# A change to a kernel

A Trainium2 kernel in raw Bass. Each change is traced through the code before it is run; then its result is given, and at the end why.

## The inputs

The reference program's inputs, by name, type and shape:

~~~text
L0_attn_x: float32 [16, 256, 256]
L0_attn_w_q: float32 [256, 256]
L0_attn_b_q: float32 [256]
L0_attn_w_k: float32 [256, 256]
L0_attn_b_k: float32 [256]
L0_attn_w_v: float32 [256, 256]
L0_attn_b_v: float32 [256]
L0_attn_w_g: float32 [256, 256]
L0_attn_b_g: float32 [256]
L0_attn_w_o: float32 [256, 256]
L0_attn_b_o: float32 [256]
L0_attn_gn_weight: float32 [256]
L0_attn_gn_bias: float32 [256]
L0_ffn_router_w: float32 [8, 256]
L0_ffn_gate_up_proj: float32 [8, 256, 1024]
L0_ffn_down_proj: float32 [8, 512, 256]
L0_ffn_shared_gate_w: float32 [256, 512]
L0_ffn_shared_up_w: float32 [256, 512]
L0_ffn_shared_down_w: float32 [512, 256]
~~~

## The kernel

This version passes the check below. Parts that the changes do not touch are left out, as marked.

~~~python
from contextlib import ExitStack
import numpy as np
import concourse.bass as bass
from concourse import mybir
F32 = mybir.dt.float32
F32R = mybir.dt.float32r
I32 = mybir.dt.int32
ALU = mybir.AluOpType
ACT = mybir.ActivationFunctionType
X = mybir.AxisListType.X
P = 128
SEQS, SEQ, D = 16, 256, 256
HEADS = 8
HD = D // HEADS
HALF = HD // 2
PAIRS = SEQS // 2
TOK = 2 * SEQ
TILES = TOK // P
NTILE = SEQS * SEQ // P
KT = D // P
EXPERTS, FF = 8, 512
FT = FF // P
SLOTS = NTILE + EXPERTS - 1
TOKENS = SEQS * SEQ
EARLY = NTILE - TILES - (EXPERTS - 1)
ROWS = 5
BLANKS = 7
OUTS = 4
TURNS = 8
RESTS = 3
LAST = SLOTS - 1
HALF_FF = FF // 2
PARTED = {3: (0, 1), 4: (2, 3), 5: (4, 5), 6: (6, 7)}
SEATS = (EXPERTS - 1) * TOKENS + SLOTS * P
SEAT = 3
EPS = 1e-5
N_IN = 8
ROUTE = 13
PASSES = ((0, 0), (0, 1), (1, 0))
def build(nc, x, w_q, b_q, w_k, b_k, w_v, b_v, w_g, b_g, w_o, b_o, gn_w, gn_b, router_w,
          gate_up, down, sh_gate, sh_up, sh_down, x_t, rotation, squares, token_seats, free_seats, out):
    ctx = ExitStack()
    with ctx:
        def scratch(name, shape, dt=F32):
            return nc.dram_tensor(name, shape, dt, kind="Internal").ap()
        def f32(ap):
            return ap.bitcast(F32)
        def tensors(stack):
            return lambda name, shape, dt=F32: stack.enter_context(nc.sbuf_tensor(name, shape, dt))
# ... lines 50 to 56 left out
        before = sb("before", [P, P], F32R)
# ... lines 58 to 189 left out
        duo = [ctx.enter_context(nc.psum_tensor(f"duo{i}", [P, 2, 512], F32)) for i in range(4)]
        def sim_duo(a, j):
            return (duo[0], duo[1], duo[3])[j % 3] if a == PAIRS - 1 else duo[j % 2]
        def sim_ring(a):
            return 3 if a == PAIRS - 1 else 2
        def q_k_bank(t, s):
            if t == 0:
                return duo[3 - s // 2][:, s % 2, :]
            if t == 2:
                return duo[2 + s // 2][:, s % 2, :]
            return duo[3][:, s % 2, :]
        def gate_bank(t, k):
            if t == 0:
                return duo[3][:, k, :]
            return duo[2][:, 1, :] if t == 1 else duo[1][:, k, :]
        def x1_duo(f):
            return duo[3] if f == PAIRS - 1 else duo[2]
        def x1T_duo(f):
            return duo[0] if f == PAIRS - 2 else x1_duo(f)
        def xT_of(t):
            return x1T if t == 1 else xT
        def new(name):
            return ctx.enter_context(nc.semaphore(name))
        class sig:
# ... lines 214 to 268 left out
            x1T_ps = new("x1T_ps")
            x1T_hi = new("x1T_hi")
            x1T_lo = new("x1T_lo")
            gu_ps = new("gu_ps")
            sact_ok = new("sact_ok")
# ... lines 274 to 287 left out
            free_out = new("free_out")
            route = new("route")
            counts_ok = new("counts_ok")
            hot_ok = new("hot_ok")
# ... lines 292 to 330 left out
        def at(value):
            return max(value, 0)
        def has(i):
            return 0 <= i < PAIRS
        def x1_of(p):
            return x1_last if p == PAIRS - 1 else x1
        def in_parts(a):
            return 1 <= a < PAIRS - 1
        def h_parts(f):
            return 0 <= f < PAIRS - 2
        def hT_lo(j):
            return (hT_lo1, hT_lo2)[j // 2][:, j % 2, :]
        def is_slot(s):
            return 0 <= s < SLOTS
        def tile_rows(dram, t, q):
            return dram.rearrange("(t q p) d -> t p q d", q=q, p=P)[t]
        def seat_wait(eng, s):
            eng.wait_ge(sig.seat_in[s % TURNS], 16 * (s // TURNS + 1))
        def rows_wait(eng, s):
            eng.wait_ge(sig.xz_in[s % ROWS], 16 * (s // ROWS + 1))
        def landed(eng, s):
            eng.wait_ge(sig.out_done[s % 2], 16 * (s // 2 + 1))
        def one(t):
            return slice(t, t + 1) if isinstance(t, int) else bass.ds(t, 1)
        def spread(vector, n=D):
            return bass.AP(vector.tensor, 0, [[0, P], [1, n]])
        def over(ap, n):
            return bass.AP(ap.tensor, ap.offset, [list(ap.ap[0]), [0, n], *[list(a) for a in ap.ap[1:]]])
        def each(ap, n):
            return bass.AP(ap.tensor, ap.offset, [*[list(a) for a in ap.ap], [0, n]])
        last_hi = xsT[:, :, :, :].rearrange("p h k n -> p (h k) n")
        last_lo = dn_rest[:, (LAST - 2 + 2) % RESTS, 0:FF].rearrange("p (f n) -> p f n", f=FT)
        def last_gu(part):
            return duo[(LAST + part) % 2]
        def last_turned(part):
            bank = duo[3][:, 1, 0:HALF_FF] if part else duo[2][:, 0, 0:HALF_FF]
            return bank.rearrange("p (f n) -> p f n", f=FT // 2)
# ... lines 368 to 374 left out
            def rot_part(s):
                f = 4 * (s % 2) + 2 * (s // 2)
                sp.dma_start(rot[:, f:f + 2, :], rotation.rearrange("p (f n) -> p f n", f=8)[:, f:f + 2, :])\
                    .then_inc(sig.rot_in[s], 16)
# ... lines 379 to 407 left out
            def gate_up_in(e):
                sp.dma_start(w_gu[:, e, :, :], gate_up[e].rearrange("(k p) n -> p k n", p=P))\
                    .then_inc(sig.egu_in[e], 16)
# ... lines 411 to 452 left out
            def sums_out(p):
                sp.wait_ge(sig.zs_ok, 2 * (p + 1))
                sp.dma_start(tile_rows(xz_d[0:TOKENS, D:2 * D], p, TILES), zs[:, :, :]).then_inc(sig.zs_out, 16)
            def down_raw_in(e):
                sp.wait_ge(sig.dn_low_ok, e)
                sp.dma_start(dn_raw[:, :].rearrange("p (k n) -> p k n", k=FT), down[e].rearrange("(k p) n -> p k n", p=P))\
                    .then_inc(sig.dn_raw_in, 16)
            def down_parts_out(e):
                rows = slice(P * e, P * (e + 1))
                sp.wait_ge(sig.dn_low_ok, e + 1)
                sp.dma_start(dn_hi_d[rows, :], f32(dn_top[:, :])).then_inc(sig.dn_top_out, 16)
                sp.dma_start(dn_lo_d[rows, :], f32(dn_low[:, :])).then_inc(sig.dn_low_out, 16)
            def down_in(e):
                sp.dma_start(f32(w_dn[:, e, :, :]).rearrange("p f d -> p (f d)"), dn_hi_d[P * e:P * (e + 1), :])\
                    .then_inc(sig.edn_in, 16)
            def rest_in(s):
                if s >= RESTS:
                    sp.wait_ge(sig.ed_ps, s - RESTS + 1)
                e = sp.value_load(slot_ei[0:1, one(s)], min_val=0, max_val=EXPERTS - 1)
                sp.dma_start(f32(dn_rest[:, (s + 2) % RESTS, :]), dn_lo_d[bass.ds(e * P, P), :])\
                    .then_inc(sig.rest_in[s % RESTS], 16)
            for t in range(PAIRS + 2):
                step(t)
            def seat_load(s):
                if s >= TURNS:
                    seat_wait(sp, s - TURNS)
                row = sp.value_load(slot_ri[0:1, one(s)], min_val=0, max_val=SEATS - P)
                sp.dma_start(seat[:, s, :], seat_d[bass.ds(row, P), :]).then_inc(sig.seat_in[s % TURNS], 16)
# ... lines 481 to 514 left out
        def _(act):
            def k_rows(w):
                return w.rearrange("(k p) n -> p k n", p=P)
# ... lines 518 to 539 left out
            def off_diagonal(a, j):
                act.wait_ge(sig.s_ps, 8 * a + j + 1)
                act.wait_ge(sig.av_ps, at(4 * a + j // 2 - 1))
                nc.scalar.activation(sims[:, j % 4, :, 1, :], sim_duo(a, j)[:, :, P:2 * P], ACT.Copy)\
                    .then_inc(sig.s_off, 1)
            def ret_copy(a, g):
                act.wait_ge(sig.av_ps, 4 * a + 2 * g + 2)
                act.wait_ge(sig.var_ok, 2 * a)
                nc.scalar.activation(retT[:, g, :], duo[2][:, g, :], ACT.Copy).then_inc(sig.retT_ok, 1)
            def squared(a):
                for i in range(2):
                    act.wait_ge(sig.rn_ps, a + 1)
                    nc.scalar.activation(retT[:, i, :], duo[3][:, i, :], ACT.Square, scale=float(HD) ** -0.5)\
                        .then_inc(sig.sq_ok, 1)
            def x1_hi(f):
                for k in range(KT):
                    act.wait_ge(sig.x1T_ps, KT * f + k + 1)
                    act.wait_ge(sig.gu_ps, 2 * FT * f)
                    act.wait_ge(sig.lgT_ps, f)
                    if f == 0:
                        act.wait_ge(sig.g_ps, KT * 2)
                        act.wait_ge(sig.qk_ps, 4 * 2)
                    nc.scalar.activation(x1T[:, 0, k, :], x1T_duo(f)[:, k, :], ACT.Copy).then_inc(sig.x1T_hi, 1)
            def gate_act(t, parts=range(KT)):
                for k in parts:
# ... lines 565 to 569 left out
            def logits_copy(f):
                act.wait_ge(sig.lgT_ps, f + 1)
                act.wait_ge(sig.lg_ps, f)
                nc.scalar.activation(lgT[:, :], x1_duo(f)[0:2 * EXPERTS, 0, :], ACT.Copy).then_inc(sig.lgT_ok, 1)
            def shared_act(f, j):
                act.wait_ge(sig.gu_ps, 2 * FT * f + 2 * j + 1)
                act.wait_ge(sig.h_ok, at(FT * f + j - 1))
                act.wait_ge(sig.h_rest, at(min(FT * f + j - 1, FT * (PAIRS - 2))))
                nc.scalar.activation(s_act[:, j % 2, :], duo[j % 2][:, 0, :], ACT.Silu).then_inc(sig.sact_ok, 1)
            def h_high(f, j):
                if h_parts(f):
                    act.wait_ge(sig.h_ok, FT * f + j + 1)
                    act.wait_ge(sig.dn_ps, 2 * f)
                    nc.scalar.activation(hT_hi[:, j, :], s_act[:, j % 2, :], ACT.Copy).then_inc(sig.h_top, 1)
# ... lines 584 to 590 left out
            def y_top(a):
                for k in range(KT):
                    act.wait_ge(sig.yT_ok, KT * a + k + 1)
                    nc.scalar.activation(yT_hi[:, k, :], yT[:, k, :], ACT.Copy).then_inc(sig.yT_top, 1)
# ... lines 595 to 619 left out
            def down_top(e):
                act.wait_ge(sig.dn_raw_in, 16 * (e + 1))
                if e:
                    act.wait_ge(sig.dn_top_out, 16 * e)
                    act.wait_ge(sig.dn_low_ok, e)
                nc.scalar.activation(dn_top[:, :], dn_raw[:, :], ACT.Copy).then_inc(sig.dn_top_ok, 1)
# ... lines 626 to 716 left out
            def rows_hi(s):
                if is_slot(s):
                    act.wait_ge(sig.xsT_ps, at(s + 1))
                    act.wait_ge(sig.eg_ps, at(2 * s))
                    nc.scalar.activation(xsT[:, 0, :, :], duo[3][:, 0, 0:D].rearrange("p (k n) -> p k n", k=KT),
                                         ACT.Copy).then_inc(sig.xsT_hi, 1)
# ... lines 723 to 746 left out
        def _(pool):
# ... lines 748 to 753 left out
            def turn(t, g):
                pool.wait_ge(sig.swap_ok, 2 * t + g + 1)
                pool.wait_ge(sig.prod_ok, 4 * t + 2 * g + 2)
                nc.gpsimd.tensor_tensor(turned[:, g, :, :], turned[:, g, :, :], swapped[:, g, :, :], ALU.add)\
                    .then_inc(sig.turned_ok, 1)
            def second_x_lo():
                for k in range(KT):
                    pool.wait_ge(sig.xT_hi, KT + k + 1)
                    nc.gpsimd.tensor_tensor(xT_of(1)[:, 1, k, :], x_in[:, k, :], f32(xT_of(1)[:, 0, k, :]), ALU.subtract)\
                        .then_inc(sig.xT_lo, 1)
# ... lines 764 to 772 left out
            def residual(a):
                pool.wait_ge(sig.c_in, 16 * 4)
                pool.wait_ge(sig.xres_in, 16 * (a + 1))
                nc.gpsimd.tensor_tensor(x_res[:, :, :], x_res[:, :, :], over(bias_o[:, :], TILES),
                                        ALU.add).then_inc(sig.xb_ok, 1)
# ... lines 778 to 788 left out
            def expert_rest(e, n):
                pool.wait_ge(sig.ew_hi, n)
                nc.gpsimd.tensor_tensor(w_gu[:, e, :, :].bitcast(F32R), w_gu[:, e, :, :], f32(w_gu_hi[:, e, :, :]),
                                        ALU.subtract).then_inc(sig.ew_lo2, 1)
            def shared_down_rest():
                pool.wait_ge(sig.wsd_hi, 1)
                nc.gpsimd.tensor_tensor(wsd_s[:, 1, :, :], wsd[:, :, :], f32(wsd_s[:, 0, :, :]), ALU.subtract)\
                    .then_inc(sig.wsd_lo, 1)
            def down_rest(e):
                pool.wait_ge(sig.dn_top_ok, e + 1)
                if e:
                    pool.wait_ge(sig.dn_low_out, 16 * e)
                nc.gpsimd.tensor_tensor(dn_low[:, :], dn_raw[:, :], f32(dn_top[:, :]), ALU.subtract)\
                    .then_inc(sig.dn_low_ok, 1)
            def seat_scores(p):
# ... lines 804 to 806 left out
                nc.gpsimd.tensor_copy(stage[:, :, 0:2], seats[:, TILES * p:TILES * p + TILES, 0:2])\
                    .then_inc(sig.ids_ok, 1)
                pool.wait_ge(sig.route, ROUTE * p + 2)
                nc.gpsimd.tensor_tensor(powed[:, :], inv_e[:, :], top[:, :], ALU.pow).then_inc(sig.pow_ok, 1)
                pool.wait_ge(sig.pow_ok, p + 1)
# ... lines 812 to 822 left out
            def take_seats(p):
                seat_scores(p)
                for q in range(TILES):
                    seat_scatter(p, q)
# ... lines 827 to 868 left out
            def scatter(s):
                pool.wait_ge(sig.of_ok, s + 1)
                if s > 1:
                    landed(pool, s - 2)
                pool.indirect_dma_start(out, bass.IndirectOffsetOnAxis(ap=seat[:, s, 1:2], axis=0),
                                        of[:, s % OUTS, :], None).then_inc(sig.out_done[s % 2], 16)
# ... lines 875 to 903 left out
        def _(dve):
            def x_lo(t):
                for k in range(KT):
                    dve.wait_ge(sig.xT_hi, KT * t + k + 1)
                    nc.vector.tensor_tensor(xT_of(t)[:, 1, k, :], x_in[:, k, :], f32(xT_of(t)[:, 0, k, :]), ALU.subtract)\
                        .then_inc(sig.xT_lo, 1)
# ... lines 910 to 923 left out
            def swap(t, g):
                dve.wait_ge(sig.prod_ok, 4 * t + 2 * g + 2)
                dve.wait_ge(sig.turned_ok, at(2 * (t - 1) + g + 1))
                nc.vector.stream_shuffle(swapped[:, g, :, :], cross[:, g, :, :],
                                         [(i + HALF) % HD for i in range(HD)]).then_inc(sig.swap_ok, 1)
# ... lines 929 to 935 left out
            def v_biased(t):
                for i in range(2):
                    dve.wait_ge(sig.v_ps, 2 * t + i + 1)
                    dve.wait_ge(sig.av_ps, 4 * t)
                    nc.vector.tensor_tensor(v[:, 2 * i:2 * i + 2, :], duo[0][:, i, :].rearrange("p (q n) -> p q n", q=2),
                                            over(bias_v[:, :], 2), ALU.add).then_inc(sig.v_ok, 1)
            def x1_lo(f):
                for k in range(KT):
                    dve.wait_ge(sig.x1T_hi, KT * f + k + 1)
                    nc.vector.tensor_tensor(x1T[:, 1, k, :], x1T_duo(f)[:, k, :], f32(x1T[:, 0, k, :]), ALU.subtract)\
                        .then_inc(sig.x1T_lo, 1)
            def variance(a):
                for i in range(2):
# ... lines 949 to 964 left out
            def gated(a):
                for k in range(KT):
                    dve.wait_ge(sig.yT_n, KT * a + k + 1)
                    dve.wait_ge(sig.gate_ok, KT * a + k + 1)
                    nc.vector.tensor_tensor(yT[:, k, :], yT[:, k, :], gateT[:, a % 2, k, :], ALU.mult)\
                        .then_inc(sig.yT_ok, 1)
            def y_rest(a):
                for k in range(KT):
                    dve.wait_ge(sig.yT_top, KT * (a - 1) + k + 1)
                    nc.vector.tensor_tensor(yT_lo[:, k, :], yT[:, k, :], f32(yT_hi[:, k, :]), ALU.subtract)\
                        .then_inc(sig.yT_rest, 1)
            def shared_product(f, j):
                dve.wait_ge(sig.gu_ps, 2 * FT * f + 2 * j + 2)
                dve.wait_ge(sig.sact_ok, FT * f + j + 1)
                dve.wait_ge(sig.dn_ps, 2 * f)
                to = s_act[:, j % 2, :] if h_parts(f) else hT[:, j, :]
                nc.vector.tensor_tensor(to, duo[j % 2][:, 1, :], s_act[:, j % 2, :], ALU.mult)\
                    .then_inc(sig.h_ok, 1)
            def h_low(f, j):
                if h_parts(f):
                    dve.wait_ge(sig.h_top, FT * f + j + 1)
                    nc.vector.tensor_tensor(hT_lo(j), s_act[:, j % 2, :], f32(hT_hi[:, j, :]), ALU.subtract)\
                        .then_inc(sig.h_rest, 1)
            def shared_sum(p, i):
                dve.wait_ge(sig.dn_ps, 2 * p + i + 1)
                dve.wait_ge(sig.x1_ok, TILES * (p + 1))
                dve.wait_ge(sig.zs_out, 16 * p)
                nc.vector.tensor_tensor(
                    zs[:, 2 * i:2 * i + 2, :], duo[2][:, i, :].rearrange("p (q n) -> p q n", q=2),
                    x1_of(p)[:, 2 * i:2 * i + 2, :], ALU.add)\
                    .then_inc(sig.zs_ok, 1)
            def output_sum(a, halves=range(2)):
                for i in halves:
                    dve.wait_ge(sig.o_ps, 2 * a + i + 1)
                    dve.wait_ge(sig.xb_ok, a + 1)
                    nc.vector.tensor_tensor(
                        x_res[:, 2 * i:2 * i + 2, :], duo[3][:, i, :].rearrange("p (q n) -> p q n", q=2),
                        x_res[:, 2 * i:2 * i + 2, :], ALU.add)\
                        .then_inc(sig.z_ok, 1)
            def statistics(p, tiles=range(TILES)):
                for q in tiles:
                    dve.wait_ge(sig.z_ok, 2 * p + q // 2 + 1)
                    nc.vector.bn_stats(stats[:, q, :], x_res[:, q, :]).then_inc(sig.st_ok, 1)
            def moments(p):
                for q in range(TILES):
                    dve.wait_ge(sig.st_ok, TILES * p + q + 1)
                    dve.wait_ge(sig.nm_ok, p)
                    nc.vector.bn_aggr(mv[:, q, :], stats[:, q, :]).then_inc(sig.mv_ok, 1)
            def expert_lo(e, n):
                dve.wait_ge(sig.ew_hi, n)
                nc.vector.tensor_tensor(w_gu[:, e, :, :].bitcast(F32R), w_gu[:, e, :, :], f32(w_gu_hi[:, e, :, :]),
                                        ALU.subtract).then_inc(sig.ew_lo, 1)
            def shared_weights_lo():
                dve.wait_ge(sig.w_hi, 5)
                nc.vector.tensor_tensor(wsgu[:, :, 1, :, :], raw_gu[:, :, :, :], f32(wsgu[:, :, 0, :, :]), ALU.subtract)\
                    .then_inc(sig.w_lo, 1)
            def later_weights_lo():
                dve.wait_ge(sig.w_hi, 7)
                nc.vector.tensor_tensor(wr[:, :, 1, :], raw_r[:, :, :], f32(wr[:, :, 0, :]), ALU.subtract)\
                    .then_inc(sig.w_lo, 1)
                nc.vector.tensor_tensor(wo_s[:, 1, :, :], wo[:, :, :], f32(wo_s[:, 0, :, :]), ALU.subtract)\
                    .then_inc(sig.w_lo, 1)
            def last_products(f):
                shared_product(f, 0)
                shared_product(f, 1)
                expert_lo(3, 5)
                for j in range(2, FT):
                    shared_product(f, j)
                expert_lo(4, 6)
                expert_lo(7, 8)
            def counted(first_, add):
                nc.vector.tensor_tensor(count[:, :], start[:, TILES, :], region[:, :], ALU.subtract).then_inc(sig.plan, 1)
                dve.wait_ge(sig.plan, first_ + 1)
                nc.vector.tensor_scalar(count_up[:, :], count[:, :], float(add), None, ALU.add).then_inc(sig.plan, 1)
                dve.wait_ge(sig.plan, first_ + 2)
                nc.vector.tensor_scalar(slots_i[:, :], count_up[:, :], 7, None, ALU.logical_shift_right)\
                    .then_inc(sig.plan, 1)
                dve.wait_ge(sig.plan, first_ + 3)
                nc.vector.tensor_copy(slots_f[:, :], slots_i[:, :]).then_inc(sig.plan, 1)
                dve.wait_ge(sig.plan, first_ + 4)
            def plan_early():
                dve.wait_ge(sig.route, ROUTE * (PAIRS - 1))
                nc.vector.memset(zero[:, :], 0.0).then_inc(sig.plan, 1)
                counted(1, 0)
                nc.vector.tensor_tensor_scan(early_end[:, :], slots_f[:, :], zero[:, :], 0.0, ALU.add, ALU.add)\
                    .then_inc(sig.plan, 1)
                nc.vector.tensor_scalar(skip[:, :], slots_f[:, :], -float(P), float(TOKENS), ALU.mult, ALU.add)\
                    .then_inc(sig.plan, 1)
                dve.wait_ge(sig.plan, 7)
                nc.vector.tensor_tensor(passed[:, :, :], each(slot_no[:, 0:EARLY], EXPERTS - 1),
                                        over(early_end[:, 0:EXPERTS - 1], EARLY), ALU.is_ge).then_inc(sig.plan, 1)
                dve.wait_ge(sig.plan, 8)
                nc.vector.tensor_tensor(skipped[:, :, :], passed[:, :, :], over(skip[:, 0:EXPERTS - 1], EARLY), ALU.mult)\
                    .then_inc(sig.plan, 1)
                nc.vector.tensor_reduce(slot_e[:, 0:EARLY], passed[:, :, :], X, ALU.add).then_inc(sig.plan, 1)
                dve.wait_ge(sig.plan, 9)
                nc.vector.tensor_reduce(slot_r[:, 0:EARLY], skipped[:, :, :], X, ALU.add).then_inc(sig.plan, 1)
                dve.wait_ge(sig.plan, 11)
                nc.vector.scalar_tensor_tensor(out=slot_row[:, 0:EARLY], in0=slot_no[:, 0:EARLY], scalar=float(P),
                                               in1=slot_r[:, 0:EARLY], op0=ALU.mult, op1=ALU.add).then_inc(sig.plan, 1)
                nc.vector.tensor_copy(slot_ei[:, 0:EARLY], slot_e[:, 0:EARLY]).then_inc(sig.plan_ok, 1)
                dve.wait_ge(sig.plan, 12)
                nc.vector.tensor_copy(slot_ri[:, 0:EARLY], slot_row[:, 0:EARLY]).then_inc(sig.plan_ok, 1)
            def plan_counts():
                dve.wait_ge(sig.route, ROUTE * PAIRS)
                counted(12, P - 1)
                nc.vector.tensor_scalar(early_end[:, :], early_end[:, :], float(EARLY), None, ALU.min).then_inc(sig.plan, 1)
                dve.wait_ge(sig.plan, 17)
                nc.vector.tensor_copy(early_n[:, 0:1], early_end[:, 0:1]).then_inc(sig.plan, 1)
                nc.vector.tensor_tensor(early_n[:, 1:EXPERTS], early_end[:, 1:EXPERTS], early_end[:, 0:EXPERTS - 1],
                                        ALU.subtract).then_inc(sig.plan, 1)
                dve.wait_ge(sig.plan, 19)
                nc.vector.tensor_tensor(count[:, :], slots_f[:, :], early_n[:, :], ALU.subtract).then_inc(sig.plan, 1)
                nc.vector.tensor_tensor(skip[:, 0:EXPERTS - 1], early_n[:, 1:EXPERTS], slots_f[:, 0:EXPERTS - 1],
                                        ALU.subtract).then_inc(sig.plan, 1)
                dve.wait_ge(sig.plan, 21)
                nc.vector.tensor_tensor_scan(slot_end[:, :], count[:, :], zero[:, :], 0.0, ALU.add, ALU.add)\
                    .then_inc(sig.plan, 1)
            def plan_late():
                late = SLOTS - EARLY
                dve.wait_ge(sig.plan, 22)
                nc.vector.tensor_tensor(passed[:, 0:late, :], each(slot_no[:, 0:late], EXPERTS - 1),
                                        over(slot_end[:, 0:EXPERTS - 1], late), ALU.is_ge).then_inc(sig.plan, 1)
                nc.vector.tensor_scalar(skip[:, 0:EXPERTS - 1], skip[:, 0:EXPERTS - 1], float(P), float(TOKENS),
                                        ALU.mult, ALU.add).then_inc(sig.plan, 1)
                dve.wait_ge(sig.plan, 24)
                nc.vector.tensor_tensor(skipped[:, 0:late, :], passed[:, 0:late, :], over(skip[:, 0:EXPERTS - 1], late),
                                        ALU.mult).then_inc(sig.plan, 1)
                nc.vector.tensor_reduce(slot_e[:, EARLY:SLOTS], passed[:, 0:late, :], X, ALU.add).then_inc(sig.plan, 1)
                nc.vector.tensor_scalar(slot_row[:, EARLY:SLOTS], slot_no[:, 0:late], early_n[:, 0:1], float(P),
                                        ALU.add, ALU.mult).then_inc(sig.plan, 1)
                dve.wait_ge(sig.plan, 25)
                nc.vector.tensor_reduce(slot_r[:, EARLY:SLOTS], skipped[:, 0:late, :], X, ALU.add).then_inc(sig.plan, 1)
                dve.wait_ge(sig.plan, 28)
                nc.vector.tensor_copy(slot_ei[:, EARLY:SLOTS], slot_e[:, EARLY:SLOTS]).then_inc(sig.plan_ok, 1)
                nc.vector.tensor_tensor(slot_row[:, EARLY:SLOTS], slot_row[:, EARLY:SLOTS], slot_r[:, EARLY:SLOTS], ALU.add)\
                    .then_inc(sig.plan, 1)
                dve.wait_ge(sig.plan, 29)
                nc.vector.tensor_copy(slot_ri[:, EARLY:SLOTS], slot_row[:, EARLY:SLOTS]).then_inc(sig.plan_ok, 1)
            def choose(p):
                dve.wait_ge(sig.lg_ps, p + 1)
                dve.wait_ge(sig.r_in, 16 * N_IN)
                parts = x1_duo(p)[:, 1, 0:2 * TILES * EXPERTS].rearrange("p (q h e) -> p q h e", h=2, e=EXPERTS)
                nc.vector.tensor_reduce(logits[:, :, :], parts.rearrange("p q h e -> p q e h"), X, ALU.add)\
                    .then_inc(sig.route, 1)
                dve.wait_ge(sig.route, at(ROUTE * p + 1))
                dve.wait_ge(sig.pow_ok, at(p))
                nc.vector.tensor_reduce(top[:, :], logits[:, :, :], X, ALU.max).then_inc(sig.route, 1)
                dve.wait_ge(sig.route, at(ROUTE * p + 2))
                nc.vector.tensor_tensor(hot[:, :, :], logits[:, :, :], each(top[:, :], EXPERTS), ALU.is_equal)\
                    .then_inc(sig.route, 1)
                dve.wait_ge(sig.route, at(ROUTE * p + 3))
                nc.vector.tensor_tensor(ranked[:, :, :], f32(hot[:, :, :]), over(priority[:, :], TILES), ALU.mult)\
                    .then_inc(sig.route, 1)
                dve.wait_ge(sig.route, at(ROUTE * p + 4))
                nc.vector.tensor_reduce(first_of[:, :], ranked[:, :, :], X, ALU.max).then_inc(sig.route, 1)
                dve.wait_ge(sig.route, at(ROUTE * p + 5))
                nc.vector.tensor_tensor(hot[:, :, :], ranked[:, :, :], each(first_of[:, :], EXPERTS), ALU.is_equal)\
                    .then_inc(sig.hot_ok, 1)
            def go_on(p):
                dve.wait_ge(sig.route, at(ROUTE * p))
                nc.vector.tensor_copy(start[:, 0, :], start[:, TILES, :]).then_inc(sig.route, 1)
            def find_seats(p):
                dve.wait_ge(sig.rank_ps, at(p + 1))
                totals = x1_duo(p)[:, 1, 3 * TILES * EXPERTS:4 * TILES * EXPERTS].rearrange("p (q e) -> p q e", e=EXPERTS)
                ranks = x1_duo(p)[:, 1, 2 * TILES * EXPERTS:3 * TILES * EXPERTS].rearrange("p (q e) -> p q e", e=EXPERTS)
                for q in range(TILES):
                    dve.wait_ge(sig.route, at(ROUTE * p + 6 + q))
                    nc.vector.tensor_tensor(start[:, q + 1, :], start[:, q, :], totals[:, q, :], ALU.add)\
                        .then_inc(sig.route, 1)
                dve.wait_ge(sig.route, at(ROUTE * p + 10))
                nc.vector.tensor_tensor(spot[:, :, :], ranks, start[:, 0:TILES, :], ALU.add).then_inc(sig.route, 1)
                dve.wait_ge(sig.route, at(ROUTE * p + 11))
                dve.wait_ge(sig.hot_ok, at(p + 1))
                nc.vector.tensor_tensor(spot[:, :, :], spot[:, :, :], f32(hot[:, :, :]), ALU.mult).then_inc(sig.route, 1)
                dve.wait_ge(sig.route, at(ROUTE * p + 12))
                nc.vector.tensor_reduce(place[:, :], spot[:, :, :], X, ALU.add).then_inc(sig.route, 1)
                dve.wait_ge(sig.route, at(ROUTE * p + 13))
                dve.wait_ge(sig.scat, at(16 * TILES * p))
                nc.vector.tensor_copy(place_i[:, :], place[:, :]).then_inc(sig.place_ok, 1)
            nc.vector.memset(y[:, 0:2, :], 0.0).then_inc(sig.blank_ok, 1)
            x_lo(0)
            dve.wait_ge(sig.wqk_in, 16 * 2)
            for g in range(2):
                cols = slice(P * g, P * (g + 1))
                dve.wait_ge(sig.w_hi, g + 1)
                nc.vector.tensor_tensor(wqk[:, :, 1, :, cols], raw_qk[:, :, :, cols], f32(wqk[:, :, 0, :, cols]),
                                        ALU.subtract).then_inc(sig.w_lo, 1)
            def rest_of_vg(n, cols):
                dve.wait_ge(sig.w_hi, n)
                nc.vector.tensor_tensor(wvg[:, 1, :, cols], raw_vg[:, :, cols], f32(wvg[:, 0, :, cols]), ALU.subtract)\
                    .then_inc(sig.w_lo, 1)
            dve.wait_ge(sig.first_in, 16 * 2)
            products(0, 0)
            dve.wait_ge(sig.wv_in, 16)
            dve.wait_ge(sig.bias_in, 16)
            v_heads = raw_vg[:, :, 0:D].rearrange("p k (h d) -> p k h d", d=HD)
            b_heads = bias_v[:, :].rearrange("p (h d) -> p h d", d=HD)
            nc.vector.tensor_reduce(mean_v[:, :, :], v_heads, X, ALU.add).then_inc(sig.center, 1)
            nc.vector.tensor_reduce(mean_b[:, :], b_heads, X, ALU.add).then_inc(sig.center, 1)
            dve.wait_ge(sig.center, 2)
            for k in range(KT):
                nc.vector.scalar_tensor_tensor(out=v_heads[:, k], in0=each(mean_v[:, k, :], HD), scalar=-1.0 / HD,
                                               in1=v_heads[:, k], op0=ALU.mult, op1=ALU.add).then_inc(sig.center, 1)
            products(0, 1)
            rest_of_vg(3, slice(0, D))
            nc.vector.scalar_tensor_tensor(out=b_heads, in0=each(mean_b[:, :], HD), scalar=-1.0 / HD,
                                           in1=b_heads, op0=ALU.mult, op1=ALU.add).then_inc(sig.center, 1)
            swap(0, 0)
            rest_of_vg(4, slice(D, 2 * D))
            products(0, 2)
            dve.wait_ge(sig.center, 5)
            v_biased(0)
            products(0, 3)
            swap(0, 1)
            dve.wait_ge(sig.ident_in, 16 * 2)
            for t in range(1, PAIRS + 2):
                a, f = t - 1, t - 2
                if t == 2:
                    products(t, 0)
                    products(t, 1)
                elif has(a):
                    masked(a, 0)
                    if t == PAIRS:
                        statistics(f, [0, 1])
                    elif has(f):
                        statistics(f)
                    masked(a, 1)
                    if t == PAIRS:
                        statistics(f, [2, 3])
                        moments(f)
                    if has(t):
                        products(t, 0)
                    if has(f) and t < PAIRS:
                        moments(f)
                    masked(a, 2)
                    if has(t):
                        products(t, 1)
                    masked(a, 3)
                if has(t):
                    products(t, 2)
                    products(t, 3)
                    swap(t, 0)
                    swap(t, 1)
                    if t != 2:
                        v_biased(t)
                if t == 1:
                    variance(a)
                    masked(t, 0)
                    masked(t, 1)
                    masked(t, 2)
                    group_norm(a)
                    masked(t, 3)
                elif t == PAIRS:
                    x1_lo(f)
                    variance(a)
                    expert_lo(0, 2)
                elif has(a):
                    x1_lo(f)
                    variance(a)
                if has(t + 1):
                    x_lo(t + 1)
                if t == PAIRS + 1:
                    last_products(f)
                elif has(f):
                    shared_product(f, 0)
                    if t < PAIRS:
                        choose(f)
                        go_on(f)
                        h_low(f, 0)
                        shared_product(f, 1)
                        group_norm(a)
                        h_low(f, 1)
                        shared_product(f, 2)
                        find_seats(f)
                        h_low(f, 2)
                    else:
                        group_norm(a, [0])
                        choose(f)
                        group_norm(a, [1])
                        shared_product(f, 1)
                        go_on(f)
                        find_seats(f)
                        gated(a)
                        shared_product(f, 2)
                        for i in range(2):
                            output_sum(a, [i])
                            statistics(a, [2 * i, 2 * i + 1])
                        moments(a)
                    shared_product(f, 3)
                    h_low(f, 3)
                    if t == PAIRS:
                        plan_early()
                        dve.wait_ge(sig.nmr_ok, PAIRS)
                        expert_lo(1, 3)
                if t == 1:
                    shared_weights_lo()
                if has(a) and t < PAIRS:
                    gated(a)
                if t == 1:
                    v_biased(t + 1)
                    later_weights_lo()
                if in_parts(a):
                    y_rest(a)
                    if t == 3:
                        expert_lo(EXPERTS - 2, 1)
                if has(f):
                    shared_sum(f, 0)
                    if t == PAIRS:
                        x1_lo(a)
                    if t <= PAIRS:
                        shared_sum(f, 1)
                    if t == PAIRS:
                        expert_lo(2, 4)
                if t == 1:
                    output_sum(a, [0])
                    statistics(a, [0, 1])
# ... lines 1282 to 1286 left out
            def rows_lo(s):
                if is_slot(s):
                    dve.wait_ge(sig.xsT_hi, at(s + 1))
                    nc.vector.tensor_tensor(xsT[:, 1, :, :], duo[3][:, 0, 0:D].rearrange("p (k n) -> p k n", k=KT),
                                            f32(xsT[:, 0, :, :]), ALU.subtract).then_inc(sig.xsT_lo, 1)
# ... lines 1292 to 1298 left out
            def hidden_lo(s):
                dve.wait_ge(sig.ehT_ok, s + 1)
                if s:
                    dve.wait_ge(sig.ed_ps, s)
                nc.vector.tensor_tensor(ehT_lo[:, :, :], duo[2][:, 0, :].rearrange("p (f n) -> p f n", f=FT),
                                        f32(ehT[:, :, :]), ALU.subtract).then_inc(sig.ehT_low_ok, 1)
# ... lines 1305 to 1330 left out
            def slot_norm(s):
                dve.wait_ge(sig.mv2_ok, s + 1)
                dve.wait_ge(sig.lnr2_ok, s + 1)
                nc.vector.tensor_scalar(of[:, s % OUTS, :], of[:, s % OUTS, :], mv2[:, s % 2, 0:1],
                                        ln2_r[:, s % 2:s % 2 + 1], ALU.subtract, ALU.mult).then_inc(sig.of_ok, 1)
# ... lines 1336 to 1350 left out
                if s < LAST:
                    hidden_lo(s)
                if s == LAST:
                    last_hidden_lo(1)
                if is_slot(s - 2) and s not in (LAST - 1, LAST):
                    slot_norm(s - 2)
                if s == 2:
                    choose(PAIRS - 1)
                    go_on(PAIRS - 1)
                if s == 4:
                    find_seats(PAIRS - 1)
                if s == 6:
                    plan_counts()
                if s == 7:
                    plan_late()
        @block.tensor
        def _(pe):
            mm = nc.tensor.matmul
            def three(out_, left, right, kt, start=True, stop=True):
                for k in range(kt):
                    for n, (a, b) in enumerate(PASSES):
                        last = mm(out_, left(a, k), right(b, k), start=start and k == 0 and n == 0,
                                  stop=stop and k == kt - 1 and n == len(PASSES) - 1)
                return last
            def project(t, s):
                side, g = s % 2, s // 2
                if t == 0:
                    pe.wait_ge(sig.xT_hi, KT)
                    pe.wait_ge(sig.w_hi, g + 1)
                    for n, (a, b) in enumerate(PASSES):
                        if n == 1:
                            pe.wait_ge(sig.xT_lo, KT)
                        if n == 2:
                            pe.wait_ge(sig.w_lo, g + 1)
                        for k in range(KT):
                            last = mm(q_k_bank(t, s), wqk[:, side, a, k, P * g:P * (g + 1)], xT_of(t)[:, b, k, :],
                                      start=n + k == 0, stop=n == len(PASSES) - 1 and k == KT - 1)
                    last.then_inc(sig.qk_ps, 1)
                    return
                pe.wait_ge(sig.xT_lo, KT * (t + 1))
                if t == 2:
                    pe.wait_ge(sig.retT_ok, 2 * t)
                    if s > 1:
                        pe.wait_ge(sig.z_ok, s - 1)
                elif s < 2:
                    pe.wait_ge(sig.prod_ok, 4 * (t - 1) + 2)
                    pe.wait_ge(sig.z_ok, at(2 * (t - 2) + s + 1))
                    if t == 1:
                        pe.wait_ge(sig.gate_ok, s + 1)
                else:
                    pe.wait_ge(sig.prod_ok, 4 * t + s - 1)
                three(q_k_bank(t, s), lambda part, k: wqk[:, side, part, k, P * g:P * (g + 1)],
                      lambda part, k: xT_of(t)[:, part, k, :], KT).then_inc(sig.qk_ps, 1)
            def similarities(a, quad):
                b, g = quad % 2, quad // 2
                pe.wait_ge(sig.turned_ok, 2 * a + g + 1)
                if quad == 0:
                    pe.wait_ge(sig.v_ok, 2 * (a + 1))
                    if a > 1:
                        pe.wait_ge(sig.gate_ok, KT * (a + 1))
                    pe.wait_ge(sig.h_ok, at(FT * (a - 1)))
                if quad == 1 and a == PAIRS - 1:
                    pe.wait_ge(sig.z_ok, 2 * a)
                for kb in range(2):
                    key = SEQ * b + P * kb
                    for i in range(4):
                        j = 2 * quad + i // 2
                        if kb == 0 and i % 2 == 0 and j >= sim_ring(a):
                            pe.wait_ge(sig.s_diag, 8 * a + j + 1 - sim_ring(a))
                        rows = slice(HD * i, HD * (i + 1))
                        last = mm(sim_duo(a, j)[:, i % 2, SEQ * kb:SEQ * kb + SEQ - P * kb],
                                  turned[rows, g, 1, key:key + P], turned[rows, g, 0, key:SEQ * (b + 1)],
                                  start=True, stop=True)
                        if kb and i % 2:
                            last.then_inc(sig.s_ps, 1)
            def values(a, n):
                b, g = n % 2, n // 2
                pe.wait_ge(sig.s_diag, 8 * a + 2 * n + 2)
                if b == 0:
                    pe.wait_ge(sig.zs_ok, at(2 * (a - 2) + g + 1))
                    if a == 0:
                        pe.wait_ge(sig.prod_ok, 4)
                    if a == 1:
                        pe.wait_ge(sig.retT_ok, 2)
                        pe.wait_ge(sig.gate_ok, KT * 2)
                for kb in range(2):
                    for i in range(4):
                        ring, half = (2 * n + i // 2) % 4, i % 2
                        lo = SEQ * b + P * kb
                        rhs = sims[:, ring, half, 0:2, :] if kb == 0 else sims[:, ring, half, 2:3, :]
                        last = mm(duo[2][HD * i:HD * (i + 1), g, lo:SEQ * (b + 1)],
                                  v[:, 2 * b + kb, HD * (4 * g + i):HD * (4 * g + i + 1)],
                                  rhs.rearrange("p b q -> p (b q)"), start=(kb == 0), stop=(kb == 1),
                                  skip_group_check=True)
                last.then_inc(sig.av_ps, 1)
            def v_project(t):
                if t == 0:
                    pe.wait_ge(sig.w_lo, 3)
                else:
                    pe.wait_ge(sig.xT_lo, KT * (t + 1))
                    pe.wait_ge(sig.s_diag, 8 * t)
                for q in range(TILES):
                    last = three(duo[0][:, q // 2, D * (q % 2):D * (q % 2 + 1)],
                                 lambda part, k: xT_of(t)[:, part, k, q * P:(q + 1) * P],
                                 lambda part, k: wvg[:, part, k, 0:D], KT)
                    if q % 2:
                        last.then_inc(sig.v_ps, 1)
            def gate_project(t, parts=range(KT)):
                if t == 0:
                    pe.wait_ge(sig.w_lo, 4)
                    pe.wait_ge(sig.prod_ok, 2)
                for n in parts:
                    if t == 1:
                        pe.wait_ge(sig.retT_ok, 2)
                        pe.wait_ge(sig.gate_ok, KT + n)
                    three(gate_bank(t, n), lambda part, k: wvg[:, part, k, D + P * n:D + P * (n + 1)],
                          lambda part, k: xT_of(t)[:, part, k, :], KT).then_inc(sig.g_ps, 1)
            def ret_transposes(a):
                pe.wait_ge(sig.ident_in, 16 * 2)
                pe.wait_ge(sig.retT_ok, 2 * (a + 1))
                pe.wait_ge(sig.s_diag, 8 * (a + 1))
                if has(a + 1):
                    pe.wait_ge(sig.prod_ok, 4 * (a + 2))
                for g in range(2):
                    for q in range(TILES):
                        last = nc.tensor.transpose(duo[3][:, q // 2, D * (q % 2) + P * g:D * (q % 2) + P * (g + 1)],
                                                   retT[:, g, q * P:(q + 1) * P], ident[:, :])
                last.then_inc(sig.rn_ps, 1)
            def x1_transposes(f):
                if f < PAIRS - 1:
                    pe.wait_ge(sig.x1_ok, TILES * (f + 1))
                if f == PAIRS - 1:
                    pe.wait_ge(sig.z_ok, 2 * PAIRS)
                elif f == PAIRS - 2:
                    pe.wait_ge(sig.s_diag, 8 * PAIRS)
                else:
                    pe.wait_ge(sig.retT_ok, 2 * (f + 2))
                    if f == 0:
                        pe.wait_ge(sig.prod_ok, 4 * 2 + 2)
                def turn_tile(k, q):
                    return nc.tensor.transpose(x1T_duo(f)[:, k, q * P:(q + 1) * P],
                                               x1_of(f)[:, q, k * P:(k + 1) * P], ident[:, :])
                if f == PAIRS - 1:
                    for q in range(TILES):
                        pe.wait_ge(sig.x1_ok, TILES * f + q + 1)
                        for k in range(KT):
                            last = turn_tile(k, q)
                            if q == TILES - 1:
                                last.then_inc(sig.x1T_ps, 1)
                else:
                    for k in range(KT):
                        for q in range(TILES):
                            last = turn_tile(k, q)
                        last.then_inc(sig.x1T_ps, 1)
            def router(f):
                pe.wait_ge(sig.x1T_lo, KT * (f + 1))
                if f == 0:
                    pe.wait_ge(sig.w_lo, 6)
                    pe.wait_ge(sig.r_in, 16 * N_IN)
                for k in range(KT):
                    for part in range(2):
                        last = mm(x1_duo(f)[0:2 * EXPERTS, 0, :], wr[:, k, :, :].rearrange("p h e -> p (h e)"),
                                  x1T[:, part, k, :], start=k + part == 0, stop=k + part == KT)
                last.then_inc(sig.lgT_ps, 1)
            def gate_up_shared(f, j, i):
                if i == 0:
                    if j < 2:
                        if has(f + 2):
                            if j == 0:
                                pe.wait_ge(sig.v_ok, 2 * (f + 3))
                            else:
                                pe.wait_ge(sig.gate_ok, KT * (f + 3))
                        elif has(f + 1):
                            pe.wait_ge(sig.s_diag, 8 * (f + 2))
                        else:
                            pe.wait_ge(sig.h_ok, FT * f)
                    else:
                        pe.wait_ge(sig.h_ok, FT * f + j - 1)
                three(duo[j % 2][:, i, :], lambda part, k: wsgu[:, i, part, k, j * P:(j + 1) * P],
                      lambda part, k: x1T[:, part, k, :], KT).then_inc(sig.gu_ps, 1)
            def logits_transposes(f):
                pe.wait_ge(sig.lgT_ok, f + 1)
                for q in range(TILES):
                    last = nc.tensor.transpose(x1_duo(f)[:, 1, 2 * q * EXPERTS:2 * (q + 1) * EXPERTS],
                                               lgT[:, q * P:(q + 1) * P], ident[0:2 * EXPERTS, 0:2 * EXPERTS])
                last.then_inc(sig.lg_ps, 1)
            def rank(f):
                pe.wait_ge(sig.hot_ok, f + 1)
                if f == 0:
                    pe.wait_ge(sig.counts_ok, 2)
                w = TILES * EXPERTS
                flat = hot[:, :, :].rearrange("p t e -> p (t e)")
                mm(x1_duo(f)[:, 1, 2 * w:3 * w], before[:, :], flat, start=True, stop=True)
                mm(x1_duo(f)[:, 1, 3 * w:4 * w], ones[:, :], flat, start=True, stop=True).then_inc(sig.rank_ps, 1)
            def y_transposes(a):
                pe.wait_ge(sig.rn_ok, 2 * (a + 1))
                for k in range(KT):
                    for q in range(TILES):
                        last = nc.tensor.transpose(duo[3][:, k, q * P:(q + 1) * P], y[:, q, k * P:(k + 1) * P], ident[:, :])
                last.then_inc(sig.yT_ps, 1)
            def slot_transposes(s):
                if is_slot(s):
                    if s == 0:
                        pe.wait_ge(sig.lgT_ok, PAIRS)
                    rows_wait(pe, s)
                    pe.wait_ge(sig.xsT_lo, at(s))
                    for k in range(KT):
                        last = nc.tensor.transpose(duo[3][:, 0, k * P:(k + 1) * P], xz[:, s % ROWS, k * P:(k + 1) * P], ident[:, :])
                    last.then_inc(sig.xsT_ps, 1)
            def shared_down(f, half):
                def down_part(q, parts):
                    if h_parts(f):
                        for n in parts:
                            for m, (a, b) in enumerate(PASSES):
                                left = hT_lo(n) if a else hT_hi[:, n, :]
                                last = mm(duo[2][:, q // 2, D * (q % 2):D * (q % 2 + 1)], left[:, q * P:(q + 1) * P],
                                          wsd_s[:, b, n, :], start=n + m == 0, stop=n == FT - 1 and m == len(PASSES) - 1)
                        return last
                    for n in parts:
                        last = mm(duo[2][:, q // 2, D * (q % 2):D * (q % 2 + 1)], hT[:, n, q * P:(q + 1) * P],
                                  wsd[:, n, :], start=(n == 0), stop=(n == FT - 1))
                    return last
                if half == 0:
                    if f == PAIRS - 1:
                        pe.wait_ge(sig.zs_ok, 2 * f)
                    else:
                        pe.wait_ge(sig.route, ROUTE * f + 11)
                    if f == 0:
                        pe.wait_ge(sig.wsd_lo, 1)
                    pe.wait_ge(sig.h_rest if h_parts(f) else sig.h_ok, FT * (f + 1) - 1)
                    down_part(0, range(FT - 1))
                    down_part(2, range(FT - 1))
                    pe.wait_ge(sig.h_rest if h_parts(f) else sig.h_ok, FT * (f + 1))
                    down_part(0, [FT - 1])
                    down_part(1, range(FT)).then_inc(sig.dn_ps, 1)
                else:
                    down_part(2, [FT - 1])
                    if f == PAIRS - 1:
                        slot_transposes(0)
                    down_part(3, range(FT)).then_inc(sig.dn_ps, 1)
            def output(a):
                pe.wait_ge(sig.c_in, 16 * 4)
                pe.wait_ge(sig.yT_ok, KT * (a + 1))
                if in_parts(a):
                    pe.wait_ge(sig.yT_rest, KT * a)
                    if a == 1:
                        pe.wait_ge(sig.w_lo, 7)
                for q in range(TILES):
                    if in_parts(a):
                        halves = (yT_hi, yT_lo)
                        last = three(duo[3][:, q // 2, D * (q % 2):D * (q % 2 + 1)],
                                     lambda part, k: halves[part][:, k, q * P:(q + 1) * P],
                                     lambda part, k: wo_s[:, part, k, :], KT)
                    else:
                        for k in range(KT):
                            last = mm(duo[3][:, q // 2, D * (q % 2):D * (q % 2 + 1)], yT[:, k, q * P:(q + 1) * P],
                                      wo[:, k, :], start=(k == 0), stop=(k == KT - 1))
                    if q % 2:
                        last.then_inc(sig.o_ps, 1)
            def expert_of(s):
                pe.wait_ge(sig.plan_ok, 2 if s < EARLY else 4)
                return pe.value_load(slot_ei[0:1, one(s)], min_val=0, max_val=EXPERTS - 1)
            pe.wait_ge(sig.blank_ok, 1)
            blank = y[:, 0:2, :].rearrange("p q d -> p (q d)")
            for n in range(BLANKS):
                mm(duo[0][:, 0, 0:D], blank[:, 0:P], blank[:, 0:D], start=True, stop=True)
            for s in range(4):
                project(0, s)
            v_project(0)
            gate_project(0)
            for t in range(1, PAIRS + 2):
                a, f = t - 1, t - 2
                if has(a):
                    for n in range(4):
                        if t != 2:
                            similarities(a, n)
                            if n:
                                values(a, n - 1)
                        if has(t):
                            project(t, n)
                    if t != 2:
                        values(a, 3)
                if has(t) and t != 2:
                    v_project(t)
                if t in (2, PAIRS):
                    x1_transposes(f)
                if has(a):
                    ret_transposes(a)
                if has(f) and 2 < t < PAIRS:
                    x1_transposes(f)
                if has(t) and t != 1:
                    gate_project(t)
                if t == 1:
                    gate_project(t, [0])
                    for n in range(4):
                        similarities(t, n)
                        if n == 0:
                            gate_project(t, [1])
                        else:
                            values(t, n - 1)
                    values(t, 3)
                if has(f):
                    router(f)
                    gate_up_shared(f, 0, 0)
                    if t == PAIRS + 1:
                        logits_transposes(f)
                    gate_up_shared(f, 0, 1)
                    if t <= PAIRS:
                        logits_transposes(f)
                    gate_up_shared(f, 1, 0)
                    gate_up_shared(f, 1, 1)
                    gate_up_shared(f, 2, 0)
                    if t == PAIRS:
                        rank(f)
                        y_transposes(a)
                    gate_up_shared(f, 2, 1)
# ... lines 1667 to 1812 left out
_INS = ["L0_attn_x", "L0_attn_w_q", "L0_attn_b_q", "L0_attn_w_k", "L0_attn_b_k", "L0_attn_w_v", "L0_attn_b_v",
# ... lines 1814 to 1816 left out
def kernel(**inputs):
# ... lines 1818 to 1821 left out
    def give(name, a):
        arrays[name] = a
        args.append(nc.dram_tensor(name, a.shape, mybir.dt.from_np(a.dtype), kind="ExternalInput").ap())
# ... lines 1825 to 1839 left out
    args.append(nc.dram_tensor("out_rows", (TOKENS + 2 * EXPERTS * P, D), F32, kind="ExternalOutput").ap())
# ... lines 1841 to 1844 left out
~~~

## The check

Each version is built for the chip and then run in the instruction-level simulator with its race detector on. The run must end, and the outputs must be finite and agree with the reference within bounds. A version can fail by a data race, a semaphore race, a deadlock, NaN or inf, wrong values, a read of memory that it has not written, or a refusal by the build. The simulator fills memory that was never written with NaN and refuses most reads of bytes that still belong to an earlier tile. The race detector takes semaphore waits and drains, with what follows from them, as order. Queue order serves between TensorE's matmuls and transposes, except in the row-tile case below; on another engine it does not order a compute instruction's write after an earlier compute instruction's read, whatever the distance. It also counts as data races, when nothing orders them, two engines on one PSUM bank and 32-partition quadrant, reads included; two matmuls from different row tiles of one tiling mode into one bank and quadrant; and two Pool instructions in which different Q7 cores both read or both write the same 16 partitions, the cores being counted from each operand's start partition. A wait on an engine's compute instruction covers its earlier compute instructions. Most reads of SBUF or PSUM bytes last written under another tensor's name are refused, padding included.

## Change 1, to the kernel above

~~~diff
--- before.py
+++ after.py
@@ -1123,7 +1123,7 @@
                     .then_inc(sig.hot_ok, 1)
             def go_on(p):
                 dve.wait_ge(sig.route, at(ROUTE * p))
-                nc.vector.tensor_copy(start[:, 0, :], start[:, TILES, :]).then_inc(sig.route, 1)
+                nc.vector.tensor_tensor(start[:, 0, :], start[:, TILES, :], start[:, TILES, :], ALU.max).then_inc(sig.route, 1)
             def find_seats(p):
                 dve.wait_ge(sig.rank_ps, at(p + 1))
                 totals = x1_duo(p)[:, 1, 3 * TILES * EXPERTS:4 * TILES * EXPERTS].rearrange("p (q e) -> p q e", e=EXPERTS)
@@ -1503,12 +1503,14 @@
                             last = turn_tile(k, q)
                         last.then_inc(sig.x1T_ps, 1)
             def router(f):
-                pe.wait_ge(sig.x1T_lo, KT * (f + 1))
+                pe.wait_ge(sig.x1T_hi, KT * (f + 1))
                 if f == 0:
                     pe.wait_ge(sig.w_lo, 6)
                     pe.wait_ge(sig.r_in, 16 * N_IN)
-                for k in range(KT):
-                    for part in range(2):
+                for part in range(2):
+                    for k in range(KT):
+                        if part:
+                            pe.wait_ge(sig.x1T_lo, KT * f + k + 1)
                         last = mm(x1_duo(f)[0:2 * EXPERTS, 0, :], wr[:, k, :, :].rearrange("p h e -> p (h e)"),
                                   x1T[:, part, k, :], start=k + part == 0, stop=k + part == KT)
                 last.then_inc(sig.lgT_ps, 1)
~~~

### Trace

1. The hunks, in order.
 - Hunk 1, `go_on`: a DVE `tensor_copy` of `start[:, TILES, :]` into `start[:, 0, :]` becomes a `tensor_tensor` max of that slice with itself. `sig.route` still rises by 1.
 - Hunk 2, `router`, entry wait: `sig.x1T_lo` at KT*(f+1) becomes `sig.x1T_hi` at KT*(f+1).
 - Hunk 2, loop: `part` moves outside `k`, and for part 1 a wait on `x1T_lo` at KT*f+k+1 is added. PSUM involved: `x1_duo(f)[0:16, 0, :]`. SBUF involved: `x1T`, `wr`.

2. Hunk 1. Both inputs are the same SBUF slice, at the same start partition, so the Trainium skill's different-quadrant hazard for two SBUF inputs does not apply. Output column 0 is disjoint from column TILES=4. max(a, a) is a for finite counts. The wait `ROUTE * p` and the single increment are as before, so the thresholds `ROUTE*p+6+q` in `find_seats` still count right: five route increments from `choose` plus this one make 6. The reads and writes touch the same bytes as the copy did. Nothing comes of this hunk.

3. Start and stop flags after the loop swap. With KT=2 the order is (part 0,k 0), (0,1), (1,0), (1,1). `start=k + part == 0` is true only for the first; `stop=k + part == KT` gives 0+0, 1, 1, 2, so true only for the last. One group, opened and closed once, and `lgT_ps` rises by 1 after the last matmul. The sum is the same apart from rounding order.

4. Operands. Does the part-0 matmul read finished data? `x1T[:, 0, k, :]` is written by ACT in `x1_hi`, each adding 1 to `x1T_hi`. For f=0 the wait is 2, for f=3 it is 8, for f=7 it is 16: both high halves have landed. `x1T[:, 1, k, :]` is written by DVE in `x1_lo`; the waits are 1 and 2 for f=0, 7 and 8 for f=3, 15 and 16 for f=7, matching the counts. The SBUF reads are closed. `gate_up_shared` follows on PE, after `x1T_lo` has reached KT*(f+1), so it also has all its inputs.

5. Output bank. Does the entry wait protect anything besides the operands? `x1_lo(f)` reads `x1T_duo(f)[:, k, :]` in PSUM, all 128 partitions. For f=0, `x1T_duo(0)` is `x1_duo(0)`, which is `duo[2]`. So DVE at k=0 reads `duo[2][:, 0, :]`, while `router(0)` writes `duo[2][0:16, 0, :]`: the same bank, the same first quadrant, the same bytes.

6. Order of those two, for f=0 (t=2). DVE k=0 waits for `x1T_hi` >= 1 and then reads bank 0. PE waits for `x1T_hi` >= 2 and then issues the part-0, k=0 matmul with start. The second increment comes from ACT's k=1 copy, whose waits are `x1T_ps`, `gu_ps`, `lgT_ps`, and for f=0 `g_ps` and `qk_ps`. None of them waits for `x1T_lo`. The first `x1T_lo` wait on PE comes only after both part-0 matmuls.

7. Could another PE wait close it? At f=0 `w_lo` >= 6 is met by `later_weights_lo` on DVE at t=1, before `x1_lo(0)` in DVE order at t=2. `ret_transposes(1)` waits `retT_ok`, `s_diag` and `prod_ok` 12; the DVE products of t=2 are issued ahead of `x1_lo(0)`, and `var_ok` 2 inside `ret_copy` belongs to the earlier pair. `gate_project(2)` has no wait. `r_in` is a load. The bodies of `products`, `masked` and `variance` are partly left out, but their printed calls give no path from the completion of `x1_lo(0)` to the router. The read and the write are unordered.

8. Other trips. f=3 repeats it in `duo[2]` bank 0. f=6 (PAIRS-2) escapes: the transposes sit in `duo[0]`, the logits in `duo[2]`. f=7 repeats it in `duo[3]` bank 0.

9. What it does to values: the matmul could overwrite partitions 0 to 15 before DVE subtracts, spoiling the low half. The Trainium skill also says that TensorE writing and VectorE reading one bank and quadrant together is a collision. No hang arises, since every count is still reached.

10. Weighing. Hunk 1 and the flags hold. The moved wait used to order DVE's read of the bank ahead of the router's write; without it, f=0 already has a PSUM write racing a read, on the same bank and quadrant, whatever the schedule. Wrong logits or lost low parts are possible consequences behind it. The forecast is a data race in `router(0)` against `x1_lo(0)`.

Verdict before the run: it fails with a data race (chance of passing: 3 in 100).

### Result

The version failed with a data race.

~~~text
PsumBankConflict: PSUM bank conflict (core 0): PE WRITE(duo2) and the earlier DVE READ(duo2) both use PSUM bank 4, partitions 0-31, and nothing orders them: the earlier instruction is DVE instruction #86 and engine PE is only synchronized with DVE instructions through #83.
Prior Instruction I-3946 : DVE TensorTensor wait:S[x1T_hi]>=1 out=[dt.float32r@x1T_set+1024:[[2048, 128], [1, 512]]] in=[dt.float32@duo2_set:[[1024, 128], [1, 512]], dt.float32@x1T_set:[[2048, 128], [1, 512]]] op=AluOpType.subtract  update:S[x1T_lo]++1
Current Instruction I-6451 :  PE Matmult wait:S[r_in]>=128 out=[dt.float32@duo2_set:[[1024, 16], [1, 512]]] in=[dt.float32r@x1T_set:[[2048, 128], [1, 512]], dt.float32r@wr_set:[[32, 128], [1, 16]]] start_tensor_calc=True stop_tensor_calc=False tile_size=(128, 32) tile_position=(0, 0) 
~~~

## Trying a fix

Steps 5 and 6 found this: DVE #86, waiting `x1T_hi` >= 1, reads bank 4 (`duo2`), which the PE matmul with `r_in` >= 128 writes; PE knows DVE only through #83. The first matmul needs `x1T_lo` at `KT * f + 1`; only bank 0 is shared.

~~~diff
--- before.py
+++ after.py
@@ -1505,4 +1505,5 @@
             def router(f):
                 pe.wait_ge(sig.x1T_hi, KT * (f + 1))
+                pe.wait_ge(sig.x1T_lo, KT * f + 1)
                 if f == 0:
                     pe.wait_ge(sig.w_lo, 6)
~~~

The added wait orders the k=0 subtraction, #86 for f=0, before the first write to its bank, for f=7 in `duo[3]` too. The k=1 subtraction reads bank 1, which PE writes only in `logits_transposes`, after the full count. DVE needs nothing from this router to reach that count, so no new deadlock is seen. A left-out DVE access that the old full wait also ordered is the remaining, small risk. Chance of passing: 93 in 100.

The patched version passed the check.

The patched version ran clean, but was not run on a chip. The patch cures the fault: the first write to the shared bank now waits for the k=0 subtraction, and the first three matmuls may still overlap the k=1 subtraction. It gives up the overlap of both part-0 matmuls with the k=0 subtraction, needlessly at f=6: "only bank 0 is shared" fails there. "PE writes only in `logits_transposes`" is also false: `rank(f)` writes bank 1 too, later. The `go_on` hunk was not tested alone.

## Why change 1 failed

The check requires order between two engines on one PSUM bank and quadrant. The old full wait on `x1T_lo` covered both the operands and the output bank.

A chip could be harmed too, if the two overlap in time: the Trainium skill lists TensorE writing and VectorE reading one bank and quadrant at once as `PSUM_COLLISION`, and the start matmul can overwrite values not yet subtracted.

The trace in hindsight. The forecast was right, for the cause the message names. Steps 5 and 6 decided it, and both hold. Step 7 leaned partly on left-out bodies; the message settles that no other wait closes the pair at f=0. The repeats of step 8 at f=3 and f=7 were never reported by a run, since the first version stopped at f=0. For f=7 the step also rests on left-out lines: the call of `x1_transposes(7)` is not printed. In the patched version the added wait covers them as well. Step 8's exemption of f=6 follows from the printed lines, though the patched version waits there too.

To carry over. When a wait is loosened because an operand is ready earlier, check whether the old wait also kept the instruction's output PSUM bank from being written while another engine was still reading or writing that bank in the same 32-partition quadrant.
